# A change to a kernel

A Trainium2 kernel in Tile for eight cores. Each change is traced through the code before it is run; then its result is given, and at the end why.

## The inputs

From the reference program:

~~~python
kernel_name = 'mk_metaformer_d2_conv_nchw1024_r4_6d2b71'
~~~

The reference program's inputs, by name, type and shape, before any split over the cores:

~~~text
x: bfloat16 [16, 256, 16, 16]
L0_conv_conv_w: bfloat16 [8, 8]
L0_conv_conv_b: bfloat16 [8]
L0_conv_gn_w: bfloat16 [8]
L0_conv_gn_b: bfloat16 [8]
L0_ffn_gate_w: bfloat16 [8, 256]
L0_ffn_w1: bfloat16 [8, 512, 256]
L0_ffn_w2: bfloat16 [8, 256, 512]
L0_ffn_w3: bfloat16 [8, 512, 256]
L1_conv_weight: bfloat16 [256, 256]
L1_conv_bias: bfloat16 [256, 1]
L1_ffn_gate_w: bfloat16 [256, 8]
L1_ffn_gate_b: bfloat16 [8]
L1_ffn_w1: bfloat16 [8, 256, 1024]
L1_ffn_b1: bfloat16 [8, 1024]
L1_ffn_w2: bfloat16 [8, 1024, 256]
L1_ffn_b2: bfloat16 [8, 256]
~~~

## The kernel

This version passes the check below. Parts that the changes do not touch are left out, as marked.

~~~python
import heapq
from concourse import mybir
import concourse.bass as bass
from concourse.dve_ops import TENSOR_MUL_SAT
from concourse.kernels.custom_comms.mesh import tile_mesh_allgather_device
BF = mybir.dt.bfloat16
F32 = mybir.dt.float32
F16 = mybir.dt.float16
U32 = mybir.dt.uint32
I32 = mybir.dt.int32
AF = mybir.ActivationFunctionType
OP = mybir.AluOpType
AX = mybir.AxisListType
ET = mybir.EngineType
E = 8
BIG = 3.0e38
HOP = 0.16
SLACK = 0.15
LAG = 0.3
def input_shard_spec():
    return {"x": (("core_a", "core_b", "hbm"), None, None, None)}
def kernel(tc, ins, outs):
    nc = tc.nc
    PS = bass.MemoryType.PSUM
    with (
        tc.tile_pool(name="const", bufs=1) as cp,
        tc.tile_pool(name="work", bufs=1) as wp,
        tc.tile_pool(name="small0", bufs=1) as s0,
        tc.tile_pool(name="small1", bufs=1) as s1,
        tc.tile_pool(name="psum", bufs=1, space=PS) as pp,
    ):
        Kernel(tc, nc, ins, outs[0], cp, wp, (s0, s1), pp).run()
class Kernel:
    def __init__(self, tc, nc, ins, out, cp, wp, sps, pp):
        self.tc, self.nc, self.ins, self.out = tc, nc, ins, out
        self.cp, self.wp, self.sps, self.pp = cp, wp, sps, pp
        self.yrn = 0
        self.done = {}
        self.sides = set()
    def image(self, b):
        self.b, self.sp = b, self.sps[b]
    BANK = {"h": 0, "h1": 2048, "g": 4096, "g1": 6144, "y": 8192, "xg": 10240, "m0": 12288, "m1": 14336}
    def bank(self, shape, dt, name, tag=None):
        tag = tag or name
        return self.pp.tile(shape, dt, name=name, tag=name + tag, offset=self.BANK[tag])
    def ps(self, shape, dt=F32):
        return self.bank(shape, dt, f"m{self.b}")
    def w(self, shape, dt, name, tag=None, bufs=1):
        return self.wp.tile(shape, dt, name=f"{name}{self.b}", tag=f"{tag or name}{self.b}", bufs=bufs)
    def weave(self, streams):
# ... lines 51 to 56 left out
        while heap:
# ... lines 58 to 66 left out
            except StopIteration:
                done[g] = t
                continue
            if y[0] == "spawn":
                n += 1
                bb = y[3] if len(y) > 3 else b
                heapq.heappush(heap, (t + y[2] + LAG * bb, n, bb, y[1], t + y[2]))
            elif y[0] == "mark":
                done[y[1]] = t
            elif y[0] == "join":
                waiting[g] = y[1:]
            else:
                start = max(t, free.get(y[0], 0.0))
                free[y[0]] = start + y[1]
                t = start + y[1] + (SLACK if g in self.sides else HOP) if len(y) == 2 else t + y[2]
            heapq.heappush(heap, (t + LAG * b, i, b, g, t))
    def loads(self):
# ... lines 84 to 92 left out
        self.sm = cp.tile([8, 11], BF, name="sm")
        self.gnb_row = cp.tile([128, 8], BF, name="gnb_row")
        self.gate0_n = cp.tile([8, 256], BF, name="gate0_n")
        self.gate1_b = cp.tile([128, 2, 8], BF, name="gate1_b")
        self.gb_row = cp.tile([1, 8], BF, name="gb_row")
        self.cb_row = cp.tile([1, 256], BF, name="cb_row")
        self.b1_n = cp.tile([128, 1024], BF, name="b1_n")
        self.b2_n = cp.tile([8, 256], BF, name="b2_n")
# ... lines 101 to 111 left out
        self.w1t = cp.tile([128, 2, E, 512], BF, name="w1t", tag="w1t")
        self.w3t = cp.tile([128, 2, E, 512], BF, name="w3t")
        self.w2t = cp.tile([128, 4, E, 256], BF, name="w2t")
        self.cwt = cp.tile([128, 2, 256], BF, name="cwt")
        self.u1 = cp.tile([128, E, 2, 1024], BF, name="u1")
        self.u2 = cp.tile([128, E, 8, 256], BF, name="u2")
# ... lines 118 to 130 left out
    def constants(self):
        nc, cp = self.nc, self.cp
        g, v = nc.gpsimd, nc.vector
        one_f = self.one_f = cp.tile([128, 128], F32, name="one_f")
        v.memset(one_f[:], 1.0)
        idf = self.idf = cp.tile([128, 128], F32, name="idf")
        g.affine_select(out=idf[:], in_=one_f[:], pattern=[[-1, 128]], compare_op=OP.is_equal, fill=0.0, base=0, channel_multiplier=1)
        bdf = self.bdf = cp.tile([128, 16, 8], F32, name="bdf")
# ... lines 139 to 141 left out
        self.negh = cp.tile([128, 4], F32, name="negh")
        v.memset(self.negh[:], -0.5)
        self.onebb = cp.tile([128, 128], BF, name="onebb")
        v.memset(self.onebb[:], 1.0)
        self.yr = []
        for i in range(2):
            t = cp.tile([128, 2, 512], BF, name=f"yr{i}")
            v.memset(t[:], 0.0)
            self.yr.append(t)
        self.pool_s = cp.tile([128, 2, 32], F32, name="pool_s")
        v.memset(self.pool_s[:], 0.0)
    def constants_dve(self):
        nc, cp, v, idf = self.nc, self.cp, self.nc.vector, self.idf
        idb = self.idb = cp.tile([128, 128], BF, name="idb")
        v.tensor_copy(idb[:], idf[:])
        for t in range(2):
            v.reduce_sum(self.pool_s[:, t, t * 8:t * 8 + 8], idf[:].rearrange("p (q w) -> p q w", w=16), axis=AX.X)
            v.reduce_sum(self.pool_s[:, t, 16:32], idf[:].rearrange("p (q w) -> p w q", w=16), axis=AX.X)
        v.tensor_scalar_mul(self.pool_s[:], self.pool_s[:], 1.0 / 16.0)
        self.rep = cp.tile([8, 16, 8], BF, name="rep")
        v.tensor_copy(self.rep[:], idb[0:8, 0:8].unsqueeze(1).to_broadcast([8, 16, 8]))
    def constants_conv(self):
# ... lines 164 to 167 left out
        prm = self.prm = cp.tile([128, 11], F32, name="prm")
        v.tensor_copy(prm[:], rp_ps[:, 0:11])
        self.wbd = cp.tile([128, 16, 8], F32, name="wbd")
        v.tensor_mul(self.wbd[:], self.bdf[:], prm[:, 0:8].unsqueeze(1).to_broadcast([128, 16, 8]))
        self.hb = cp.tile([128, 1], F32, name="hb")
        v.tensor_scalar_mul(self.hb[:], prm[:, 8:9], 0.5)
        self.sgn = cp.tile([128, 2], F32, name="sgn")
# ... lines 175 to 177 left out
    def constants_softmax(self):
        nc, cp, prm = self.nc, self.cp, self.prm
        v = nc.vector
        x12 = cp.tile([128, 5], F32, name="x12")
        e9 = cp.tile([128, 9], F32, name="e9")
        d9 = cp.tile([128, 9], F32, name="d9")
# ... lines 184 to 188 left out
        yield
        v.tensor_scalar(out=d9[:], in0=e9[:], scalar1=-1.0, scalar2=1.0, op0=OP.mult, op1=OP.add)
        yield
        v.reciprocal(d9[:], d9[:])
        yield
        v.scalar_tensor_tensor(out=e9[:], in0=e9[:], scalar=1.0, in1=d9[:], op0=OP.add, op1=OP.mult)
        yield
        v.reduce_sum(x12[:, 1:2], e9[:, 0:8], axis=AX.X)
# ... lines 197 to 204 left out
    def constants_pool(self):
        nc, cp = self.nc, self.cp
        g = nc.gpsimd
        self.iota8 = cp.tile([128, 8], F32, name="iota8")
        g.iota(self.iota8[:], pattern=[[1, 8]], base=0, channel_multiplier=0, allow_small_or_imprecise_dtypes=True)
        self.iota1 = cp.tile([128, 512], F16, name="iota1")
        g.iota(self.iota1[:], pattern=[[1, 512]], base=1, channel_multiplier=0, allow_small_or_imprecise_dtypes=True)
        self.upper = cp.tile([128, 128], BF, name="upper")
        g.affine_select(out=self.upper[:], in_=self.onebb[:], pattern=[[1, 128]], compare_op=OP.is_ge, fill=0.0, base=0, channel_multiplier=-1)
    def constants_gate(self):
        nc, cp = self.nc, self.cp
        v = nc.vector
        gc = self.gc = cp.tile([128, 2, 2, 8], F32, name="gc")
# ... lines 218 to 227 left out
        for k in range(2):
            v.scalar_tensor_tensor(out=gc[:, :, k], in0=sg[:, 0:16].rearrange("p (l e) -> p l e", l=2), scalar=-1.0 / 256.0, in1=gc[:, :, k], op0=OP.mult, op1=OP.add)
        self.gateb = cp.tile([128, 8], F32, name="gateb")
        v.tensor_copy(self.gateb[:], sg[:, 16:24])
        yield
    def constants_mid(self):
        nc, cp = self.nc, self.cp
        cw = self.bank([128, 512], F32, "side", "xg")
        for k in range(2):
            nc.tensor.matmul(cw[:, 0:256], lhsT=self.onebb[:], rhs=self.cwt[:, k], start=(k == 0), stop=(k == 1))
        nc.tensor.matmul(cw[:, 256:512], lhsT=self.onebb[0:1, :], rhs=self.cb_row[:], start=True, stop=True)
        for k in range(2):
            nc.vector.scalar_tensor_tensor(out=self.cwt[:, k], in0=cw[:, 0:256], scalar=-1.0 / 256.0, in1=self.cwt[:, k], op0=OP.mult, op1=OP.add)
        self.cb_bc = cp.tile([128, 256], BF, name="cb_bc")
        nc.scalar.copy(self.cb_bc[:], cw[:, 256:512])
        yield "P", 0.4
        yield "V", 0.7
        yield "A", 0.3
        bp = self.bank([128, 10, 8], BF, "side", "xg")
        for f in range(10):
            nc.tensor.transpose(bp[:, f], (self.b1_n[0:8, f * 128:(f + 1) * 128] if f < 8 else self.b2_n[:, (f - 8) * 128:(f - 7) * 128]), self.idb[0:8, 0:8])
        self.bT = cp.tile([128, 10, 8], F32, name="bT")
        nc.scalar.copy(self.bT[:], bp[:])
        yield "P", 0.3
        yield "A", 0.2
    def exp_nonpos(self, dst, src, shape, tag, bias=0.0):
        nc = self.nc
        t = self.sp.tile(shape, F32, name=tag)
        nc.scalar.activation(t[:], src, AF.Tanh, scale=0.5, bias=bias)
        d = self.sp.tile(shape, F32, name=tag + "d")
        nc.vector.tensor_scalar(out=d[:], in0=t[:], scalar1=-1.0, scalar2=1.0, op0=OP.mult, op1=OP.add)
        nc.vector.reciprocal(d[:], d[:])
        nc.vector.scalar_tensor_tensor(out=dst, in0=t[:], scalar=1.0, in1=d[:], op0=OP.add, op1=OP.mult)
    def stats(self, mv, src, n):
        st = self.sp.tile([128, 4, 6], F32, name="st")
        for t in range(n):
            self.nc.vector.bn_stats(st[:, t], src[:, t])
        for t in range(n):
            self.nc.vector.bn_aggr(mv[:, t, 0:2], st[:, t])
    def rstd_dve(self, mv, nm, eps):
        v = self.nc.vector
        v.tensor_scalar_add(mv[:, :, 1], mv[:, :, 1], eps)
        v.tensor_scalar_mul(nm, mv[:, :, 0], -1.0)
    def rstd_pool(self, mv, nm):
        g = self.nc.gpsimd
        g.tensor_tensor(out=mv[:, :, 1], in0=mv[:, :, 1], in1=self.negh[:, 0:2], op=OP.pow)
        g.tensor_mul(mv[:, :, 2], nm, mv[:, :, 1])
    def norm_act(self, dst, src, mv):
        self.nc.scalar.activation(dst, src, AF.Identity, bias=mv[:, 2:3], scale=mv[:, 1:2])
    def norm_dve(self, dst, src, mv):
        self.nc.vector.tensor_scalar(out=dst, in0=src, scalar1=mv[:, 1:2], scalar2=mv[:, 2:3], op0=OP.mult, op1=OP.add)
    def transposes(self, tp, src, ident, ks=(0, 1)):
        for k in ks:
            for t in range(2):
                self.nc.tensor.transpose(tp[:, k, t * 128:(t + 1) * 128], src[:, t, k * 128:(k + 1) * 128], ident[:])
    def conv0(self):
# ... lines 284 to 286 left out
        mv0, nm = sp.tile([128, 4, 3], F32, name="mv0"), sp.tile([128, 4], F32, name="nm0")
        mvb = [mv0[:, 2 * b:2 * b + 2] for b in range(2)]
        nmb = [nm[:, 2 * b:2 * b + 2] for b in range(2)]
        xnk = [self.wp.tile([128, 2, 256], F32, name=f"xnk{b}", tag=f"tmp{b}") for b in range(2)]
# ... lines 291 to 301 left out
        xn = cp.tile([128, 4, 256], F32, name="xn")
        pl = self.wp.tile([128, 2, 4, 2, 16], F32, name="pl")
        sg = self.wp.tile([128, 2, 4, 2, 16], F32, name="sg")
# ... lines 305 to 311 left out
        def means(b):
            for k in range(2):
                for t in range(2):
                    o = (2 * b + k) * 32
                    T.matmul(pp[:, o:o + 32], lhsT=xnk[b][:, t, k * 128:(k + 1) * 128], rhs=self.pool_s[:, t], start=(t == 0), stop=(t == 1))
        def gates(r):
            cps = self.bank([128, 512], F32, f"m{r}")
            T.matmul(cps[:, 0:128], lhsT=self.wbd[:].rearrange("p g o -> p (g o)"), rhs=pl[:, r].rearrange("p q c d -> p (q c d)"), start=True, stop=True)
            a.activation(sg[:, r].rearrange("p q c d -> p (q c d)"), cps[:, 0:128], AF.Tanh, bias=self.hb[:], scale=0.5)
# ... lines 321 to 328 left out
        gts = [[self.wp.tile([128, 4, 256], F32, name=f"gt{b}", tag=f"pe{b}")] for b in range(2)]
        u0, u1 = gts[0][0], gts[1][0]
        def rows(w, q):
            return w[:, q, 0].unsqueeze(3).to_broadcast([128, q.stop - q.start, 16, 16])
        def cols(w, q):
            return w[:, q, 1].unsqueeze(2).to_broadcast([128, q.stop - q.start, 16, 16])
        def px(x, q):
            return x[:, q].rearrange("p q (h w) -> p q h w", h=16)
        halves = [slice(0, 2), slice(2, 4)]
        v.tensor_scalar_add(sg[:, 1, :, 0], sg[:, 1, :, 0], 1.0)
        v.tensor_scalar(out=sg[:, 1, :, 1], in0=sg[:, 1, :, 1], scalar1=1.0, scalar2=self.sgn[:, 0:1], op0=OP.add, op1=OP.mult)
        sm = self.constants_softmax()
        for q in halves:
# ... lines 342 to 352 left out
        mvg = sp.tile([128, 2, 4, 2], F32, name="mvg")
        A, Bc, rs = (sp.tile([128, 2, 4], F32, name=n) for n in ("A", "Bc", "rs"))
        st = sp.tile([128, 4, 6], F32, name="st")
# ... lines 356 to 363 left out
        ym = sp.tile([128, 4], F32, name="ym")
# ... lines 365 to 368 left out
        junk = self.wp.tile([128, 256], F32, name="junk", tag="xhT0")
# ... lines 370 to 372 left out
        ms = sp.tile([128, 4], F32, name="ms")
        g.tensor_mul(ms[:], mvg[:, 0, :, 0], mvg[:, 0, :, 0])
        g.tensor_sub(rs[:, 0], mvg[:, 0, :, 1], ms[:])
        g.tensor_scalar(out=rs[:, 0], in0=rs[:, 0], scalar1=0.0, scalar2=16e-5, op0=OP.max, op1=OP.add)
        g.tensor_tensor(out=rs[:, 0], in0=rs[:, 0], in1=self.negh[:], op=OP.pow)
        v.tensor_scalar_mul(A[:, 1], rs[:, 1], self.sgn[:, 1:2])
        cf = sp.tile([128, 2, 4], F32, name="cf")
# ... lines 380 to 384 left out
        bw = [self.wp.tile([128, 4, 128], F32, name=f"bw{r}", tag=f"bw{r}") for r in range(2)]
        wps = [self.bank([128, 4, 256], F32, "hg"[b]) for b in range(2)]
        def weigh(r, q):
            a.activation(bw[r][:, q], self.bdm, AF.Identity, scale=cf[:, r, q:q + 1])
            T.matmul(wps[q // 2][:, 2 * (q % 2)], lhsT=bw[r][:, q], rhs=(u0, u1)[r][:, q], start=(r == 1), stop=(r == 0))
        weigh(1, 0)
        yr, yb = sp.tile([4, 16], F32, name="yrm"), sp.tile([4, 16, 8], F32, name="yb")
# ... lines 392 to 395 left out
        s6 = sp.tile([128, 12], F32, name="s6")
        yd = sp.tile([128, 4], F32, name="yd")
        v.tensor_mul(Bc[:, 1], mvg[:, 1, :, 0], cf[:, 1])
        v.tensor_sub(yd[:], ym[:], yp[:, 128:132])
        v.tensor_scalar(out=s6[:, 8:12], in0=Bc[:, 1], scalar1=-1.0, scalar2=self.gx, op0=OP.mult, op1=OP.add)
        v.tensor_scalar(out=A[:, 0], in0=rs[:, 0], scalar1=self.prm[:, 9:10], scalar2=None, op0=OP.mult)
        self.exp_nonpos(s6[:, 0:4], yd[:], [128, 4], "e2")
        weigh(1, 2)
        v.tensor_mul(Bc[:, 0], mvg[:, 0, :, 0], A[:, 0])
        v.tensor_mul(cf[:, 0], A[:, 0], s6[:, 0:4])
        v.tensor_scalar(out=Bc[:, 0], in0=Bc[:, 0], scalar1=-1.0, scalar2=self.prm[:, 10:11], op0=OP.mult, op1=OP.add)
        v.tensor_mul(s6[:, 4:8], Bc[:, 0], s6[:, 0:4])
        T.matmul(yp[:, 132:144], lhsT=self.bdm, rhs=s6[:], start=True, stop=True)
        weigh(1, 3)
        yi, hc = sp.tile([128, 4], F32, name="yi"), sp.tile([128, 4], F32, name="hc")
        v.reciprocal(yi[:], yp[:, 132:136])
        v.tensor_mul(cf[:, 0], cf[:, 0], yi[:])
        v.tensor_mul(hc[:], yp[:, 136:140], yi[:])
        v.tensor_add(hc[:], hc[:], yp[:, 140:144])
        v.tensor_scalar_mul(hc[:], hc[:], 0.5)
        th = [self.wp.tile([128, 2, 256], F32, name=f"th{b}", tag=f"tmp{b}") for b in range(2)]
        x1T = [self.wp.tile([128, 2, 256], F32, name=f"x1T{b}") for b in range(2)]
        x1p = [self.bank([128, 2, 256], F32, f"m{b}") for b in range(2)]
        for q in range(4):
            weigh(0, q)
        for q in range(4):
            b, k = q // 2, q % 2
            a.activation(th[b][:, k], wps[b][:, 2 * k], AF.Tanh, bias=hc[:, q:q + 1], scale=0.5)
            v.scalar_tensor_tensor(out=th[b][:, k], in0=th[b][:, k], scalar=1.0, in1=xn[:, q], op0=OP.add, op1=OP.mult)
            v.scalar_tensor_tensor(out=x1T[b][:, k], in0=th[b][:, k], scalar=0.5, in1=self.xin[b][:, 1, k], op0=OP.mult, op1=OP.add)
            for t in range(2):
                T.transpose(x1p[b][:, t, k * 128:(k + 1) * 128], x1T[b][:, k, t * 128:(t + 1) * 128], self.idf[:])
            self.warm(1, "xg")
        return x1p, x1T
    def warm(self, n, tag):
        junk = self.bank([128, 512], F32, "warm", tag)
        for _ in range(n):
            self.nc.tensor.matmul(junk[:], lhsT=self.idb[:], rhs=self.w1t[:, 0, 0], start=True, stop=True)
    def front(self):
        nc = self.nc
        x1p, x1T = self.conv0()
        mv = self.sp.tile([128, 4, 3], F32, name="mvf")
        nm = self.sp.tile([128, 4], F32, name="nm0")
        xh = [self.wp.tile([128, 2, 256], BF, name=f"xh{b}") for b in range(2)]
        lp = self.bank([128, 512], F32, "xg")
        for b in range(2):
            self.logits(0, b, x1T[b], lp)
        self.warm(5, "h")
        for b in range(2):
            m = mv[:, 2 * b:2 * b + 2]
            n = nm[:, 2 * b:2 * b + 2]
            self.stats(m, x1p[b], 2)
            self.rstd_dve(m, n, 1e-5)
            self.rstd_pool(m, n)
        r = self.choose(0, lp, mv, 2)
        for t in range(2):
            self.norm_act(xh[0][:, t], x1p[0][:, t], mv[:, t])
        self.warm(2, "h")
        for b in range(2):
            r["pe"].append(self.wp.tile([128, 2, E, 256], BF, name=f"pe{b}"))
            r["pwT"].append(self.wp.tile([128, 4, 256], BF, name=f"pwT{b}"))
        self.positions(r)
        for b in range(2):
            self.build(r, b, 2, None)
        for t in range(2):
            self.norm_act(xh[1][:, t], x1p[1][:, t], mv[:, 2 + t])
        self.x1b = [self.wp.tile([128, 2, 256], BF, name=f"x1b{b}") for b in range(2)]
        self.x1l = [self.wp.tile([128, 2, 256], BF, name=f"x1l{b}", tag=("pl", "sg")[b]) for b in range(2)]
        for b in range(2):
            nc.gpsimd.tensor_copy(self.x1b[b][:], x1T[b][:])
            nc.gpsimd.tensor_sub(self.x1l[b][:], x1T[b][:], self.x1b[b][:])
        self.warm(6, "h")
        return xh, r
    def joint_stream(self, xh, r):
        yield from self.load(0, 0, r["ci"][0:1], {b: r["co"][0:1, b] for b in range(2)}, r)
        side = self.side0(r)
        self.sides.add(side)
        yield "spawn", side, 1.0
        yield from self.ffn0(xh, r, side)
    def side0(self, r):
        gens = [self.constants_mid()]
        self.sides.add(gens[0])
        yield "spawn", gens[0], 6.0
        yield from self.chances(r)
        for b in range(2):
            gens.append(self.place(r, b))
            self.sides.add(gens[-1])
            yield "spawn", gens[-1], 0.1
        yield "join", *gens
    def second(self, tails):
        yield "join", *tails
        r = self.choose(1, self.lp, [m[2] for m in self.mids], 2)
        yield "V", 1.4
        self.warm(1, "h")
        yield "P", 0.2
        for b in range(2):
            r["pe"].append(self.wp.tile([128, 2, E, 256], BF, name=f"pe{b}"))
            r["pwT"].append(self.wp.tile([128, 4, 256], BF, name=f"pwT{b}"))
        self.positions(r)
        yield "V", 1.4, 0.6
        side = self.side1(r)
        self.sides.add(side)
        yield "spawn", self.image_stream(0, r, side), 0.0, 0
        yield "spawn", side, 1.5
        yield "spawn", self.image_stream(1, r, side), 0.2, 1
    def side1(self, r):
        yield from self.chances(r)
        for b in range(2):
            yield from self.place(r, b)
    def image_stream(self, b, r, side):
        engines = (ET.PE, ET.Activation, ET.DVE)
        yield from self.load(1, b, r["ci"][0:1, b], {b: r["co"][0:1, b]}, r, engines[b:])
        if b == 1:
            yield "", 0.0, 6.0
            for e in range(2):
                self.build(r, b, e, None)
                yield "V", 0.4, 1.0
            yield "join", "ffn10"
        x3T, xh3, _ = self.mids[b]
        yield from self.ffn1(b, xh3, r, side, x3T)
    def logits(self, l, b, xT, lp):
        for t in range(2):
            for k in range(2):
                o = (2 * b + t) * 8
                self.nc.tensor.matmul(lp[:, o:o + 8], lhsT=xT[:, k, t * 128:(t + 1) * 128], rhs=self.gc[:, l, k], start=(k == 0), stop=(k == 1))
    def choose(self, l, lp, mv, nb):
        nc, sp = self.nc, self.sp
        v, n = nc.vector, 2 * nb
        lg = sp.tile([128, n, 8], F32, name=f"lg{nb}")
        if l == 0:
            v.tensor_copy(lg[:].rearrange("p t e -> p (t e)"), lp[:, 0:8 * n])
        else:
            for t in range(n):
                v.scalar_tensor_tensor(out=lg[:, t], in0=lp[:, t * 8:t * 8 + 8], scalar=mv[t // 2][:, t % 2, 1:2], in1=self.gateb[:], op0=OP.mult, op1=OP.add)
        mx = sp.tile([128, n, 8], F32, name=f"mx{nb}")
        ix = sp.tile([128, n, 8], U32, name=f"ix{nb}")
        for t in range(n):
            v.max(mx[:, t], lg[:, t])
        for t in range(n):
            v.max_index(ix[:, t], mx[:, t], lg[:, t])
        oh = sp.tile([128, n, 2, 8], F32, name=f"oh{nb}")
        v.tensor_tensor(out=oh[:], in0=self.iota8[:].unsqueeze(1).unsqueeze(1).to_broadcast([128, n, 2, 8]), in1=ix[:, :, 0:2].unsqueeze(3).to_broadcast([128, n, 2, 8]), op=OP.is_equal)
        mk = sp.tile([128, n, 8], BF, name=f"mk{nb}")
        v.tensor_add(mk[:], oh[:, :, 0], oh[:, :, 1])
        rp = self.bank([128, 512], F32, "y")
        for b in range(nb):
            o, m0, m1 = 24 * b, mk[:, 2 * b], mk[:, 2 * b + 1]
            nc.tensor.matmul(rp[:, o + 16:o + 24], lhsT=self.onebb[:], rhs=m0, start=True, stop=False)
            nc.tensor.matmul(rp[:, o + 16:o + 24], lhsT=self.onebb[:], rhs=m1, start=False, stop=True)
            nc.tensor.matmul(rp[:, o:o + 8], lhsT=self.upper[:], rhs=m0, start=True, stop=True)
            nc.tensor.matmul(rp[:, o + 8:o + 16], lhsT=self.onebb[:], rhs=m0, start=True, stop=False)
            nc.tensor.matmul(rp[:, o + 8:o + 16], lhsT=self.upper[:], rhs=m1, start=False, stop=True)
        return {"l": l, "nb": nb, "mx": mx, "oh": oh, "mk": mk, "rp": rp, "mv": mv, "pe": [], "pwT": []}
    def positions(self, r):
        nc, sp = self.nc, self.sp
        v, nb, rp = nc.vector, r["nb"], r["rp"]
        n = 2 * nb
        rp4 = rp[:, 0:24 * nb].rearrange("p (b e) -> p b e", e=24)
        rk = rp4[:, :, 0:16].rearrange("p b (t e) -> p b t e", t=2)
        ci = sp.tile([1, 8] if r["l"] == 0 else [1, nb, 8], I32, name=f"ci{r['l']}")
        co = sp.tile([1, nb, 8], I32, name=f"co{nb}")
        cn = sp.tile([128, nb, 8], F32, name=f"cn{nb}")
        cs = sp.tile([128, nb, 8], F32, name=f"cs{nb}")
        if r["l"] == 1:
            v.tensor_scalar(out=ci[:], in0=rp4[0:1, :, 16:24], scalar1=1.0, scalar2=None, op0=OP.max)
        else:
            v.tensor_copy(cn[:], rp4[:, :, 16:24])
            v.scalar_tensor_tensor(out=ci[:], in0=cn[0:1, 0], scalar=1.0, in1=cn[0:1, 1], op0=OP.max, op1=OP.max)
        lpos = sp.tile([128, nb, 2, 8], F32, name=f"lpos{nb}")
        v.tensor_mul(lpos[:], rk, r["mk"][:].rearrange("p (b t) e -> p b t e", t=2))
        r.update(ci=ci, co=co, lpos=lpos)
        for b in range(nb):
            if b == 0 or r["l"] == 0:
                self.build(r, b, 0, None)
        if r["l"] == 1:
            v.tensor_copy(cn[:], rp4[:, :, 16:24])
        for b in range(nb):
            v.tensor_tensor_scan(cs[:, b], self.one_f[:, 0:8], cn[:, b], 0.0, op0=OP.mult, op1=OP.add)
        v.tensor_sub(cs[:], cs[:], cn[:])
        v.tensor_copy(co[:], cs[0:1])
        for b in range(nb):
            if b == 0 or r["l"] == 0:
                self.build(r, b, 1, None)
        gpe = sp.tile([128, nb, 2, 8], F32, name=f"gpe{nb}")
        v.tensor_add(gpe[:], rk, cs[:].unsqueeze(2).to_broadcast([128, nb, 2, 8]))
        r["gpe"] = gpe
    def build(self, r, b, e, sd):
        i = b if r["nb"] == 2 else 0
        for t in range(2):
            o, src = r["pe"][i][:, t, e], self.iota1[:, 0:256]
            if sd is not None:
                o, src = o.shape_from_register(sd), src.shape_from_register(sd)
            self.nc.vector.tensor_scalar(out=o, in0=src, scalar1=r["lpos"][:, i, t, e:e + 1], scalar2=None, op0=OP.is_equal)
    def chances(self, r):
        nc, sp = self.nc, self.sp
        v, nb, l = nc.vector, r["nb"], r["l"]
        n = 2 * nb
        mx, mv = r["mx"], r["mv"]
        gpo = sp.tile([128, n, 2], F32, name=f"gpo{nb}")
        gpt = sp.tile([128, n, 2, 8], F32, name=f"gpt{nb}")
        v.tensor_mul(gpt[:], r["oh"][:], r["gpe"][:].rearrange("p b t e -> p (b t) e").unsqueeze(2).to_broadcast([128, n, 2, 8]))
        dx = sp.tile([128, n, 8], F32, name=f"dx{nb}")
        v.tensor_sub(dx[:], mx[:], mx[:, :, 0:1].to_broadcast([128, n, 8]))
        v.reduce_sum(gpo[:], gpt[:], axis=AX.X)
        yield "V", 0.4
        if l == 0:
            v.tensor_mul(dx[:], dx[:], mv[:, :, 1:2].to_broadcast([128, n, 8]))
            yield "V", 0.1
        ex = sp.tile([128, n, 8], F32, name=f"ex{nb}")
        t = sp.tile([128, n, 8], F32, name=f"et{nb}")
        d = sp.tile([128, n, 8], F32, name=f"ed{nb}")
        nc.scalar.activation(t[:], dx[:], AF.Tanh, scale=0.5)
        yield "A", 0.11
        v.tensor_scalar(out=d[:], in0=t[:], scalar1=-1.0, scalar2=1.0, op0=OP.mult, op1=OP.add)
        yield "V", 0.1
        v.reciprocal(d[:], d[:])
        yield "V", 0.25
        v.scalar_tensor_tensor(out=ex[:], in0=t[:], scalar=1.0, in1=d[:], op0=OP.add, op1=OP.mult)
        yield "V", 0.1
        se = sp.tile([128, n], F32, name=f"se{nb}")
        v.reduce_sum(se[:], ex[:], axis=AX.X)
        if l == 0:
            s2 = sp.tile([128, n], F32, name="s2")
            v.tensor_add(s2[:], ex[:, :, 0], ex[:, :, 1])
            v.scalar_tensor_tensor(out=se[:], in0=se[:], scalar=1e-8, in1=s2[:], op0=OP.mult, op1=OP.add)
            yield "V", 0.3
        yield "V", 0.1
        v.reciprocal(se[:], se[:])
        pr = sp.tile([128, n, 2], F32, name=f"pr{nb}")
        yield "V", 0.1
        v.tensor_mul(pr[:], ex[:, :, 0:2], se[:].unsqueeze(2).to_broadcast([128, n, 2]))
        yield "V", 0.1
        r.update(gpo=gpo, pr=pr)
    def place(self, r, b):
        nc, v, l = self.nc, self.nc.vector, r["l"]
        i = b if r["nb"] == 2 else 0
        gpo, pr = r["gpo"], r["pr"]
        for t in range(2):
            pw = self.wp.tile([128, 2, 512], BF, name="pw", bufs=2)
            q = 2 * i + t
            for j in range(2):
                v.tensor_scalar(out=pw[:, j], in0=self.iota1[:], scalar1=gpo[:, q, j:j + 1], scalar2=pr[:, q, j:j + 1], op0=OP.is_equal, op1=OP.mult)
                yield "V", 0.33
            yield "", 0.0, 1.2
            tp = self.bank([128, 4, 128], F32, "side", "xg") if l == 0 else self.ps([128, 4, 128])
            for c in range(4):
                for j in range(2):
                    nc.tensor.matmul(tp[:, c], lhsT=pw[:, j, c * 128:(c + 1) * 128], rhs=self.idb[:], start=(j == 0), stop=(j == 1))
            nc.scalar.copy(r["pwT"][i][:, :, t * 128:(t + 1) * 128], tp[:])
            yield "P", 0.6
            yield "A", 0.48
    def load(self, l, b, ci, cos, r, engines=(ET.PE, ET.Activation, ET.DVE)):
        shapes = [self.load_shapes(l, b, ci, en) for en in engines]
        vo = r.setdefault("vo", {})
        for i, co in cos.items():
            shapes.append(self.load_offsets(vo, i, co))
        for g, dt in zip(shapes, (0.0, 0.0, 0.1, 0.4, 0.5)):
            yield "spawn", g, dt
        yield "join", *shapes[:len(engines)]
    def load_shapes(self, l, b, ci, en):
        nc = self.nc
        _, c = nc.values_load_multi_w_load_instructions(ci, engines=(en,), min_val=1, max_val=256, skip_runtime_bounds_check_because="counts of 256 tokens, at least 1")
        eng = {ET.DVE: nc.vector, ET.PE: nc.tensor, ET.Activation: nc.scalar}[en]
        sets = {
            (0, ET.PE): {0: lambda n: [(1, n)], 8: lambda n: [(2, n)], 16: lambda n: [(1, 2 * n)]},
            (0, ET.Activation): {16: lambda n: [(1, 2 * n), (512, 2)], 0: lambda n: [(1, 2 * n)]},
            (0, ET.DVE): {0: lambda n: [(1, n)], 16: lambda n: [(1, 2 * n)]},
            (1, ET.PE): {0: lambda n: [(1, n)], 16: lambda n: [(0, n)]},
            (1, ET.Activation): {0: lambda n: [(1, n)], 16: lambda n: [(1, n), (256, 4)]},
            (1, ET.DVE): {0: lambda n: [(1, n)], 16: lambda n: [(1, n), (256, 2)]},
        }[l, en]
        for o, shape in sets.items():
            for h in range(2):
                r = range(4 * h, 4 * h + 4)
                eng.move_shape([eng.shape_register(o + 8 * b + i) for i in r], [shape(c[i]) for i in r])
        yield {ET.DVE: "V", ET.PE: "P", ET.Activation: "A"}[en], {ET.DVE: 0.6, ET.PE: 0.6, ET.Activation: 1.0}[en]
    def load_offsets(self, vo, b, co):
        _, o = self.nc.values_load_multi_w_load_instructions(co, engines=(ET.Pool,), min_val=0, max_val=512, skip_runtime_bounds_check_because="sums of counts of 512 choices")
        vo[b] = o
        yield "G", 0.7
    def ffn0(self, xh, r, side):
        nc, wp = self.nc, self.wp
        T, S, V, G = nc.tensor, nc.scalar, nc.vector, nc.gpsimd
# ... lines 679 to 685 left out
        def gather(e):
            xp = self.bank([128, 2, 512], F32, "xx", "m0")
            sr, so, s2 = T.shape_register(e), T.shape_register(8 + e), S.shape_register(16 + e)
            for k in range(2):
                for b in range(2):
                    for t in range(2):
                        T.matmul(xp[:, k].rearrange("p (c b) -> p c b", b=2)[:, :, b].shape_from_register(so), lhsT=xh[b][:, t, k * 128:(k + 1) * 128], rhs=pe[b][:, t, e].shape_from_register(sr), start=(t == 0), stop=(t == 1))
            xg = xgs[e] = wp.tile([128, 2, 512], BF, name="xgs", bufs=2)
            S.activation(xg[:].shape_from_register(s2), xp[:].shape_from_register(s2), AF.Copy)
        def up(e, p, which):
            sr, s2, v2 = T.shape_register(16 + e), S.shape_register(16 + e), V.shape_register(16 + e)
            if which == 0:
                both = self.bank([128, 2, 512], F32, "up", "h")
                ps = [both[:, f] for f in range(2)]
            else:
                ps = [self.bank([128, 512], F32, "up", n)[:] for n in ("g", "g1")]
            w = (self.w1t, self.w3t)[which]
# ... lines 703 to 706 left out
            if which == 0:
                si = ups[e, p] = wp.tile([128, 2, 512], BF, name="si", bufs=2)
                S.activation(si[:].shape_from_register(s2), both[:].shape_from_register(s2), AF.Silu)
            else:
                if p == 0:
                    acts[e] = wp.tile([128, 4, 512], BF, name="aa", tag="a1", bufs=2)
                for f in range(2):
                    V.custom_op(TENSOR_MUL_SAT, out=acts[e][:, 2 * p + f].shape_from_register(v2), in0=ps[f].shape_from_register(v2), in1=ups[e, p][:, f].shape_from_register(v2), s0=BIG, s1=-BIG)
        def down(e, k):
            sr, sa = T.shape_register(16 + e), S.shape_register(e)
            yp = self.bank([128, 512], F32, "yy", "h" if (e, k) == (E - 1, 1) else "y")
            for f in range(4):
                T.matmul(yp[:].shape_from_register(sr), lhsT=self.w2t[:, f, e, k * 128:(k + 1) * 128], rhs=acts[e][:, f].shape_from_register(sr), start=(f == 0), stop=(f == 3))
            S.activation(self.yr[e % 2][:, k].shape_from_register(sa), yp[:].shape_from_register(sa), AF.Copy)
        def pack(e, b):
            G.tensor_copy(yTp[b][:, :, bass.ds(vo[b][e], 256)], self.yr[e % 2][:].rearrange("p k (c b) -> p k c b", b=2)[:, :, :, b])
# ... lines 723 to 725 left out
        for e in range(E):
# ... lines 727 to 732 left out
            if e + 3 < E:
                self.build(r, 0, e + 3, V.shape_register(e + 3))
                yield "V", 0.3, 0.0
            if e + 1 < E:
# ... lines 737 to 747 left out
            yield "P", 0.26, 0.26
            yield "V", 0.45, 0.0
            if e > 0:
                down(e - 1, 1)
                yield "P", 0.26, 0.26
                yield "A", 0.21, 0.0
                pack(e - 1, 0)
                pack(e - 1, 1)
                yield "G", 1.1, 0.0
            if e + 3 < E:
                self.build(r, 1, e + 3, V.shape_register(e + 3))
                yield "V", 0.3, 0.0
        ys = []
        for b in range(2):
            self.image(b)
            ys.append(self.w([128, 4, 256], BF, "ys", tag="tmp"))
        def transpose(b, half):
            tp = self.bank([128, 2, 256], BF, "tp", "h1" if half == b else "h")
            for q in range(2):
                for k in range(2):
                    c = (2 * half + q) * 128
                    T.transpose(tp[:, q, k * 128:(k + 1) * 128], yTp[b][:, k, c:c + 128], self.idb[:])
            return tp
        op0 = [self.bank([128, 256], F32, "op", n) for n in ("m0", "m1")]
        op1 = self.bank([128, 2, 256], F32, "op", "g")
        ops = [[o[:] for o in op0], [op1[:, t] for t in range(2)]]
        def residual(b):
            for t in range(2):
                for k in range(2):
                    for x in (self.x1b[b], self.x1l[b]):
                        T.matmul(ops[b][t][:, k * 128:(k + 1) * 128], lhsT=x[:, k, t * 128:(t + 1) * 128], rhs=self.idb[:], start=(x is self.x1b[b] and k == 0 and (b == 0 or t == 0)), stop=False)
        def scatter(b, half):
            for t in range(2):
                for q in (2 * half, 2 * half + 1):
                    T.matmul(ops[b][t], lhsT=pwT[b][:, q, t * 128:(t + 1) * 128], rhs=ys[b][:, q], start=False, stop=(q == 3 and (b == 0 or t == 1)))
        def scatter_T(b, half):
            for k in range(2):
                for q in (2 * half, 2 * half + 1):
                    T.matmul(opT[b][:, k], lhsT=ys[b][:, q, k * 128:(k + 1) * 128], rhs=pwT[b][:, q], start=(k == 0 and q == 0), stop=(k == 1 and q == 3))
        residual(0)
        for k in range(2):
            down(E - 1, k)
            yield "P", 0.6
        yield "join", side
        tp = [transpose(b, 0) for b in range(2)]
        S.copy(ys[0][:, 0:2], tp[0][:])
        V.tensor_copy(ys[1][:, 0:2], tp[1][:])
        for b in range(2):
            pack(E - 1, b)
        opT = [self.bank([128, 2, 256], F32, "opT", n) for n in ("y", "g1")]
        self.cvp = {0: self.bank([128, 2, 256], F32, "cvp", "xg")}
        def tail(b):
            if b == 0:
                self.conv_x1(0)
            else:
                residual(1)
            scatter(b, 0)
            scatter_T(b, 0)
            yield "P", 0.9 + 0.5 * b, 0.0
            tp = transpose(b, 1)
            yield "P", 0.25
            V.tensor_copy(ys[b][:, 2:4], tp[:])
            yield "V", 0.34
            scatter(b, 1)
            yield "P", 0.5
            scatter_T(b, 1)
            yield "P", 0.5, 0.0
            yield from self.mid(b, ops[b], opT[b])
        self.mids = [None, None]
        tails = [tail(b) for b in range(2)]
        for b in range(2):
            yield "spawn", tails[b], 0.8 + 0.6 * b, b
        yield "spawn", self.second(tails), 5.0
    def conv_x1(self, b):
        for t in range(2):
            for k in range(2):
                self.nc.tensor.matmul(self.cvp[b][:, t], lhsT=self.x1b[b][:, k, t * 128:(t + 1) * 128], rhs=self.cwt[:, k], start=(t == 0 and k == 0), stop=False)
    def ffn1(self, b, xh, r, side, out):
        nc, wp, pp = self.nc, self.wp, self.pp
        yTp = self.w([128, 2, 768], BF, "yTp")
        T, S, V, G = nc.tensor, nc.scalar, nc.vector, nc.gpsimd
        xgs, acts = {}, {}
        pe, pwT = r["pe"][b], r["pwT"][b]
        def gather(e):
            xp = self.bank([128, 2, 256], F32, "xg")
            sr, sv = T.shape_register(8 * b + e), V.shape_register(16 + 8 * b + e)
            for k in range(2):
                for t in range(2):
                    T.matmul(xp[:, k].shape_from_register(sr), lhsT=xh[:, t, k * 128:(k + 1) * 128], rhs=pe[:, t, e].shape_from_register(sr), start=(t == 0), stop=(t == 1))
            xg = xgs[e] = wp.tile([128, 2, 256], BF, name="xgs1", tag="xgs", bufs=2)
            if e == 0:
                sa = S.shape_register(8 * b)
                for k in range(2):
                    S.activation(xg[:, k].shape_from_register(sa), xp[:, k].shape_from_register(sa), AF.Copy)
                return
            V.tensor_scalar(out=xg[:].shape_from_register(sv), in0=xp[:].shape_from_register(sv), scalar1=1.0, scalar2=None, op0=OP.mult)
        def up_pe(ps, f, e, stop):
            sr = T.shape_register(8 * b + e)
            for k in range(2):
                T.matmul(ps.shape_from_register(sr), lhsT=self.u1[:, e, k, f * 128:(f + 1) * 128], rhs=xgs[e][:, k].shape_from_register(sr), start=(k == 0), stop=(stop and k == 1))
        def up4(e):
            sr, sr0, s4 = T.shape_register(8 * b + e), T.shape_register(16 + 8 * b + e), S.shape_register(16 + 8 * b + e)
            ps = self.bank([128, 4, 256], F32, "h")
            acts[e] = wp.tile([128, 8, 256], BF, name="a1", bufs=2)
            for f in range(4):
                up_pe(ps[:, f], f, e, False)
                T.matmul(ps[:, f].shape_from_register(sr), lhsT=self.b1_n[:, f * 128:(f + 1) * 128], rhs=self.idb[:, e:e + 1].to_broadcast([128, 256]).shape_from_register(sr0), start=False, stop=True)
            S.activation(acts[e][:, 0:4].shape_from_register(s4), ps[:].shape_from_register(s4), AF.Silu)
        def up2(e, p):
            sa = S.shape_register(8 * b + e)
            ps = self.bank([128, 2, 256], F32, "up1", ("g", "g1")[p])
            for i in range(2):
                up_pe(ps[:, i], 4 + 2 * p + i, e, True)
            for i in range(2):
                f = 4 + 2 * p + i
                S.activation(acts[e][:, f].shape_from_register(sa), ps[:, i].shape_from_register(sa), AF.Silu, bias=self.bT[:, f, e:e + 1])
        ypk = {}
        def down_pe(e):
            sr = T.shape_register(8 * b + e)
            yp = ypk[e] = self.bank([128, 2, 256], F32, "y")
            a = acts.pop(e)
            for k in range(2):
                c = slice(k * 128, (k + 1) * 128)
                for f in range(8):
                    T.matmul(yp[:, k].shape_from_register(sr), lhsT=self.u2[:, e, f, c], rhs=a[:, f].shape_from_register(sr), start=(f == 0), stop=(f == 7))
        def down_out(e):
            sv = V.shape_register(8 * b + e)
            yr = self.yr[self.yrn % 2][:, self.yrn // 2 % 2].rearrange("p (k c) -> p k c", k=2)
            self.yrn += 1
            yp = ypk.pop(e)
            for k in range(2):
                V.tensor_scalar(out=yr[:, k].shape_from_register(sv), in0=yp[:, k].shape_from_register(sv), scalar1=self.bT[:, 8 + k, e:e + 1], scalar2=None, op0=OP.add)
            G.tensor_copy(yTp[:, :, bass.ds(r["vo"][b][e], 256)], yr)
        def down(e):
            down_pe(e)
            down_out(e)
        gather(0)
        if b == 0:
            for _ in self.load_shapes(1, 1, r["ci"][0:1, 1], ET.PE):
                pass
        yield "P", 0.15
        yield "A", 0.28
        for e in range(E):
            up4(e)
            yield "P", 0.4
            yield "A", 0.28, 0.0
            if e + 1 < E:
                gather(e + 1)
                yield "P", 0.15, 0.15
                yield "V", 0.18, 0.0
            if e + 2 < E:
                self.build(r, b, e + 2, V.shape_register(8 * b + e + 2))
                yield "V", 0.3, 0.0
            for p in range(2):
                up2(e, p)
                yield "P", 0.13, 0.13
                yield "A", 0.38, 0.0
            if e > 0:
                down(e - 1)
                yield "P", 0.5
                yield "V", 0.36, 0.0
                yield "G", 0.6, 0.0
        yield "mark", f"ffn1{b}"
        yield "", 0.0, 0.3
        ys = self.w([128, 4, 256], BF, "ys", tag="tmp")
        def transpose(half):
            tp = self.ps([128, 2, 256], BF) if half == 0 else self.bank([128, 2, 256], BF, "xg")
            for q in range(2):
                for k in range(2):
                    c = (2 * half + q) * 128
                    T.transpose(tp[:, q, k * 128:(k + 1) * 128], yTp[:, k, c:c + 128], self.idb[:])
            return tp
        yield "join", side
        down_pe(E - 1)
        tp = transpose(0)
        down_out(E - 1)
        S.copy(ys[:, 0:2], tp[:])
        yield "P", 0.75
        yield "A", 0.16, 0.5
        yield "A", 0.48, 0.0
        yield "G", 0.6
        mine = self.w([128, 2, 256], BF, "mine", tag="xhT")
        if b == 0:
            both = self.ps([128, 2, 256])
            op_ = [both[:, h] for h in range(2)]
        else:
            op_ = [self.ps([128, 256])[:], self.bank([128, 256], F32, "y")[:]]
        def scatter(h, half):
            c = slice(h * 128, (h + 1) * 128)
            for q in (2 * half, 2 * half + 1):
                T.matmul(op_[h], lhsT=ys[:, q, c], rhs=pwT[:, q], start=(q == 0 and (b == 1 or h == 0)), stop=(q == 3 and (b == 1 or h == 1)))
        for h in range(2):
            scatter(h, 0)
        yield "P", 0.53, 0.0
        tp = transpose(1)
        V.tensor_copy(ys[:, 2:4], tp[:])
        yield "P", 0.25
        yield "V", 0.34
        scatter(0, 1)
        if b == 0:
            scatter(1, 1)
        yield "P", 0.27, 0.27
        self.finish(b, 0, mine, out, op_[0])
        if b == 1:
            scatter(1, 1)
        yield "V", 0.34, 0.0
        self.finish(b, 1, mine, out, op_[1])
        yield "V", 0.34, 0.0
    def mid(self, b, op_, opT):
        nc = self.nc
        v, g = nc.vector, nc.gpsimd
        mv = self.sp.tile([128, 2, 3], F32, name="mv", bufs=2)
        nm = self.sp.tile([128, 2], F32, name="nm")
        def stats(mv, src, eps):
            st = self.sp.tile([128, 4, 6], F32, name="st")
            for t in range(2):
                v.bn_stats(st[:, t], src[t])
                yield "V", 0.34, 0.34
            for t in range(2):
                v.bn_aggr(mv[:, t, 0:2], st[:, t])
            self.rstd_dve(mv, nm[:], eps)
            yield "V", 0.4, 0.45
        o2T = self.w([128, 2, 256], BF, "o2T", tag="xhT")
        for k in range(2):
            nc.scalar.copy(o2T[:, k], opT[:, k])
            yield "A", 0.27, 0.0
        yield from stats(mv, op_, 1e-6)
        g.tensor_tensor(out=mv[:, :, 1], in0=mv[:, :, 1], in1=self.negh[:, 0:2], op=OP.pow)
        yield "G", 0.7, 0.0
        if b == 1:
            self.cvp[1] = self.bank([128, 2, 256], F32, "cvp", "h1")
            self.conv_x1(1)
        if b == 0:
            self.warm(1, "h")
        for t in range(2):
            for k in range(2):
                nc.tensor.matmul(self.cvp[b][:, t], lhsT=o2T[:, k, t * 128:(t + 1) * 128], rhs=self.cwt[:, k], start=False, stop=(t == 1 and k == 1))
        if b == 0:
            self.warm(2, "h")
        yield "P", 0.5 + 0.3 * b, 0.0
# ... lines 988 to 992 left out
        for t in range(2):
            v.scalar_tensor_tensor(out=acc3[:, t], in0=self.cvp[b][:, t], scalar=mv[:, t, 1:2], in1=accb[:, t], op0=OP.mult, op1=OP.add)
            yield "V", 0.4, 0.4
        mv = self.sp.tile([128, 2, 3], F32, name="mv", bufs=2)
        yield from stats(mv, [acc3[:, t] for t in range(2)], 1e-5)
        self.rstd_pool(mv, nm[:])
        yield "G", 0.85, 0.0
# ... lines 1000 to 1017 left out
    def finish(self, b, h, mine, x3T, op_):
        nc = self.nc
        nc.vector.tensor_add(mine[:, h], x3T[:, h], op_)
        if not hasattr(self, "every"):
            self.every = self.cp.tile([128, 2, 2, 8, 256], BF, name="every", tag="w1t")
        tile_mesh_allgather_device(self.tc, self.every[:, b, h], mine[:, h], "R p f -> S p R f", replica_groups=[list(range(8))])
        nc.sync.dma_start(
            out=self.out.rearrange("(r b) (k p) h w -> b k p r (h w)", b=2, k=2)[b, h],
            in_=self.every[:, b, h])
    def run(self):
        self.loads()
        self.constants()
        with self.tc.manual_schedule(engines={ET.PE, ET.Activation, ET.DVE, ET.Pool}):
            state = self.front()
            self.weave([(0.0, 0, self.joint_stream(*state))])
~~~

## The check

Each version is built for the chip and then run in the instruction-level simulator with its race detector on. The run must end, and the outputs must be finite and agree with the reference within bounds. A version can fail by a data race, a semaphore race, a deadlock, NaN or inf, wrong values, a read of memory that it has not written, or a refusal by the build. The simulator fills memory that was never written with NaN and refuses most reads of bytes that still belong to an earlier tile. Tile gives a tile its slot at its first write; tiles of one tag take their slots in the order in which the code first writes them, while other ready work may be reordered; a deadlock over slots is found when the kernel is built.

## Change 1, to the kernel above

~~~diff
--- before.py
+++ after.py
@@ -493,20 +493,24 @@
             r["pwT"].append(self.wp.tile([128, 4, 256], BF, name=f"pwT{b}"))
         self.positions(r)
         yield "V", 1.4, 0.6
-        side = self.side1(r)
-        self.sides.add(side)
-        yield "spawn", self.image_stream(0, r, side), 0.0, 0
+        places = [self.place(r, b) for b in range(2)]
+        side = self.side1(r, places)
+        self.sides.update([side] + places)
+        yield "spawn", self.image_stream(0, r, places[0]), 0.0, 0
         yield "spawn", side, 1.5
-        yield "spawn", self.image_stream(1, r, side), 0.2, 1
-    def side1(self, r):
+        yield "spawn", self.image_stream(1, r, places[1]), 0.2, 1
+    def side1(self, r, places):
         yield from self.chances(r)
-        for b in range(2):
-            yield from self.place(r, b)
+        yield "spawn", places[0], 0.0
+        yield "spawn", places[1], 6.0
     def image_stream(self, b, r, side):
-        engines = (ET.PE, ET.Activation, ET.DVE)
-        yield from self.load(1, b, r["ci"][0:1, b], {b: r["co"][0:1, b]}, r, engines[b:])
-        if b == 1:
-            yield "", 0.0, 6.0
+        cos = {b: r["co"][0:1, b]}
+        if b == 0:
+            yield from self.load(1, b, r["ci"][0:1, b], cos, r)
+        else:
+            yield from self.load(1, b, r["ci"][0:1, b], cos, r, (ET.Activation,))
+            yield "", 0.0, 5.0
+            yield from self.load_shapes(1, b, r["ci"][0:1, b], ET.DVE)
             for e in range(2):
                 self.build(r, b, e, None)
                 yield "V", 0.4, 1.0
@@ -835,7 +839,7 @@
                 for t in range(2):
                     T.matmul(xp[:, k].shape_from_register(sr), lhsT=xh[:, t, k * 128:(k + 1) * 128], rhs=pe[:, t, e].shape_from_register(sr), start=(t == 0), stop=(t == 1))
             xg = xgs[e] = wp.tile([128, 2, 256], BF, name="xgs1", tag="xgs", bufs=2)
-            if e == 0:
+            if e < 2 and e <= 1 - b:
                 sa = S.shape_register(8 * b)
                 for k in range(2):
                     S.activation(xg[:, k].shape_from_register(sa), xp[:, k].shape_from_register(sa), AF.Copy)
@@ -894,7 +898,10 @@
             if e + 1 < E:
                 gather(e + 1)
                 yield "P", 0.15, 0.15
-                yield "V", 0.18, 0.0
+                if b == 0 and e == 0:
+                    yield "A", 0.28, 0.0
+                else:
+                    yield "V", 0.18, 0.0
             if e + 2 < E:
                 self.build(r, b, e + 2, V.shape_register(8 * b + e + 2))
                 yield "V", 0.3, 0.0
~~~

### Trace

1. The diff, hunk by hunk.
 - `second`: builds `places`, passes it to `side1`, and gives each `image_stream` its own place generator to join instead of the whole side.
 - `side1`: runs `chances`, then spawns `places[0]` at 0.0 and `places[1]` at 6.0. Touched: tag `pw` (2 bufs), bank `m0`, `pwT{b}`.
 - `image_stream`: image 1 loads ACT shapes first and DVE shapes 5.0 later. Touched: DVE shape registers 8..15 and 24..31.
 - `gather` in `ffn1`: the ACT copy branch now also takes e = 1 for b = 0. Touched: tag `xgs` (2 bufs), bank `xg`, ACT shape register `8 * b`.
 - the `yield` after `gather(e + 1)`: a scheduling hint, A instead of V.

2. Places and the join. Is any `gpo` or `pr` read before it is set? `place` reads `r["gpo"]` at its first step, and `side1` spawns it only after `yield from self.chances(r)`, whose last statement is `r.update(gpo=gpo, pr=pr)`. The generators are created earlier, but a generator body does not run until its first step. Image 0 needs only `pwT[0]`: `pwT = r["pe"][b], r["pwT"][b]` with b = 0, written by `places[0]`. Image 1 needs `pwT[1]`, written by `places[1]`, which it joins. Readers and writers match.

3. Bank `m0`. `place` at l = 1 takes `self.ps`, and the spawns without a fourth field inherit the parent's b. `second` is itself spawned without that field from the stream started with b = 0, so both places would use `m0`. Can `places[1]` land inside image 0's tail, where `both = self.ps(...)` stays open over several yields? Image 0 no longer joins it. Within `place`, the matmuls into `tp` and the `nc.scalar.copy` out of it stand without a yield between, so each tile is opened and closed in one step. Image 0's `both` opens after eight trips, each holding P 0.4 and `up2` steps of A and P occupancy, those after e = 0 also `down` steps; ACT alone carries at least 0.28 + 2·0.38 ≈ 1.04 per trip, roughly 8 units over the trips. `places[1]` starts 6.0 after `chances` and needs four V steps of 0.33, two waits of 1.2 and the P/A steps, about 6 more in sum. The overlap is thus not excluded by a join, and deciding it needs the part of `weave` left out. It stays an open, possible risk, not a finding.

4. Image 1's loads. `load` with `(ET.Activation,)` makes `shapes` of one ACT generator plus one offsets generator, and `join` takes `shapes[:1]`. That is consistent. DVE registers for b = 1 are `o + 8 * b + i` = 8..15 and 24..31. Their first readers: `self.build(r, b, e, None)` for e = 0, 1 uses no register; `build(... V.shape_register(8 * b + e + 2))` and `gather(1)` come in `ffn1(1)`, which starts after `load_shapes(... ET.DVE)` in the same generator. PE's registers 8..15 and 24..31 are still loaded by image 0, in `load_shapes(1, 1, r["ci"][0:1, 1], ET.PE)` after `gather(0)`, and image 1 joins `ffn10` before using them. `ET.PE` was not in image 1's list before either, since `engines[1:]` dropped it. ACT registers come from the joined load. Nothing is read unset here.

5. The `gather` branch, by hand. The condition `e < 2 and e <= 1 - b`: for b = 0 it holds at e = 0 and e = 1; for b = 1 only at e = 0. The branch body is unchanged:
`sa = S.shape_register(8 * b)`
For b = 0 that is register 0. What does register 0 hold on ACT? `(1, ET.Activation): {0: lambda n: [(1, n)], ...}` is moved to `eng.shape_register(o + 8 * b + i)` with `shape(c[i])`, so register 0 holds `(1, c[0])`, the count of expert 0; expert 1 is in register 1.
 - e = 0: matmuls write `xp[:, k]` with `sr = T.shape_register(0)`, c[0] columns; ACT copies c[0]. Right.
 - e = 1: matmuls write with `T.shape_register(1)`, c[1] columns. ACT copies c[0] columns, as the index lacks `+ e`.
 - e = 2 (a middle trip) and e = 7 (the last): `V.tensor_scalar` with `sv = V.shape_register(16 + e)`, shape `[(1, n), (256, 2)]` of expert e. Right.
 - b = 1, e = 0: register 8 holds c[0] of image 1. Right.

6. Does anything equalise c[0] and c[1]? `ci` at l = 1 is `v.tensor_scalar(out=ci[:], in0=rp4[0:1, :, 16:24], scalar1=1.0, ... op0=OP.max)`: per-expert counts clipped at 1, with no maximum over experts. 256 tokens make two choices each over 8 experts, so counts average 64 and differ in general.
 - c[0] > c[1], say 70 and 60: ACT reads `xp` columns 60..69 in each k half. This `xp` tile was first written by the e = 1 matmuls in columns 0..59 only; columns 60..69 still hold the e = 0 `xp` tile's data in the same bank `xg`. The simulator refuses that read.
 - c[0] < c[1], say 60 and 70: `xg` gets columns 0..59. `up_pe` then reads `xgs[1][:, k]` with `T.shape_register(1)`, columns 0..69. Columns 60..69 of this new tile were not written; the slot of tag `xgs` last held a tile from `ffn0`. This read is refused too.
 Only an exact tie escapes, and it would have to hold in each of eight cores' own shards.

7. Operand legality: an ACT read of PSUM into an SBUF bf16 tile is what e = 0 already performs, and ScalarE reads PSUM by the Trainium skill's PSUM page. No new tile, shape or tag size appears, so space does not change. The changed `yield` alters only modelled time.

8. Weighing. The count mismatch in `gather(1)` of image 0 does not depend on scheduling and arises near the start of layer 1's FFN. The `m0` interleaving of step 3 is only possible, and would show at build time as a slot cycle if it occurred. The forecast is a refused read of stale bytes, either in `xp` or in `xgs[1]`, depending on which count is larger.

Verdict before the run: it reads memory that it has not written, or goes out of bounds (chance of passing: 4 in 100).

### Result

The version read memory that it had not written, or went out of bounds.

~~~text
concourse.bass_interp.WorkerFailure: Worker process crashed during simulation: 1 (exit code 1), 3 (exit code 1), 4 (exit code 1), 5 (exit code 1), 6 (exit code 1), 7 (exit code 1), 8 (exit code 1)
Worker 1 raised RuntimeError: Attempt to read data for psum tensor xg_1816 (id: 124) accessed memory that's potentially conflicting with
- xg_1758 (line 45, id: 122)
~~~

## Trying a fix

Steps 5 and 6 found it: on worker 1 the ACT copy in `gather(1)` of image 0 takes c[0] columns of `xg_1816`, of which only c[1] were written; the rest still belong to `xg_1758`, the e = 0 tile. The register index lacks `+ e`.

~~~diff
--- before.py
+++ after.py
@@ -841,5 +841,5 @@
             xg = xgs[e] = wp.tile([128, 2, 256], BF, name="xgs1", tag="xgs", bufs=2)
             if e < 2 and e <= 1 - b:
-                sa = S.shape_register(8 * b)
+                sa = S.shape_register(8 * b + e)
                 for k in range(2):
                     S.activation(xg[:, k].shape_from_register(sa), xp[:, k].shape_from_register(sa), AF.Copy)
~~~

ACT register `8 * b + e` holds c[e], as `up2` already uses it, so the copy, the matmuls into `xp` and those reading `xgs[e]` cover equal columns. For e = 0 nothing changes. The failing version got through the build, and the patch leaves the order of yields alone, so a slot cycle in `m0` is unlikely. A fault later in layer 1 that this one hid remains possible but small. Chance of passing: 92 in 100.

The patched version passed the check.

The pass confirms that the width of the ScalarE copy was the fault; the patched version was not run on a chip. The patch cures it with no added order, and every hunk of the change stays. That `xg_1758` is "the e = 0 tile" is only likely: the message does not say which gather wrote it. The other printed shape registers read in `ffn1` already follow `e`, so no further place needs mending.

## Why change 1 failed

A copy whose width comes from a shape register must stay within the columns written to its source and, where its output is a new tile that nothing else has written, must cover the columns that are later read from it. Here both are the c[1] columns. The check supplies the rule: it refuses most reads of bytes that still belong to an earlier tile. Before the change, `if e == 0:` protected the line, since `e` added nothing there.

A chip raises no such refusal. With c[0] larger, the extra columns land in `xgs[1]` beyond those that `up_pe` reads, so by the code they are harmless. With c[0] smaller, `up_pe` takes stale columns that feed real tokens: wrong values (not run).

The trace in hindsight. The forecast was right; steps 5 and 6 decided it, and the message fits the case c[0] > c[1] on the worker that it quotes. Step 6's refusal for c[0] < c[1] is shown by no run.

Step 3's sum holds: for one place the yields are four of 0.33 (1.32), two of 1.2 (2.4), two of 0.6 and two of 0.48 (2.16), 5.88 before hops. Its doubt about bank `m0` rested on the left-out part of `weave`. The patched version has the same spawns and passed, which settles it for the check. Step 7's "alters only modelled time" is too narrow: `weave` pushes each stream on its heap by that time, so the changed `yield` can also change the order in which the streams emit their instructions. The pass shows no harm from it in this kernel.

To carry over. When a branch once reached only with index 0 is opened to further indices, check every register or slice inside it for an index that was dropped because it was zero, and compare the written width with the read width.
